# A change to a kernel

A Trainium2 kernel in raw Bass for eight cores. Each change is traced through the code before it is run; then its result is given, and at the end why.

## The inputs

From the reference program:

~~~python
kernel_name = 'mk_recurrent_d1_jaxref_2048_3717c6'
~~~

The reference program's inputs, by name, type and shape, before any split over the cores:

~~~text
L0_attn_x: float32 [4, 4096, 2048]
L0_attn_nu_log: float32 [256]
L0_attn_theta_log: float32 [256]
L0_attn_B_re: float32 [256, 2048]
L0_attn_B_im: float32 [256, 2048]
L0_attn_C_re: float32 [2048, 256]
L0_attn_C_im: float32 [2048, 256]
L0_attn_D: float32 [2048]
L0_ffn_w_router: float32 [2048]
L0_ffn_b_router: float32 []
L0_ffn_norm1_w: float32 [2048]
L0_ffn_wv: float32 [2048, 2048]
L0_ffn_bv: float32 [2048]
L0_ffn_wo: float32 [2048, 2048]
L0_ffn_norm2_w: float32 [2048]
L0_ffn_w_gate: float32 [2048, 5632]
L0_ffn_w_up: float32 [2048, 5632]
L0_ffn_w_down: float32 [5632, 2048]
~~~

## The kernel

This version passes the check below. Parts that the changes do not touch are left out, as marked.

~~~python
import numpy as np
import contextlib
import concourse.bass as bass
import concourse.mybir as mybir
from concourse.bass_utils import run_bass_kernel_spmd
F32 = mybir.dt.float32
BF16 = mybir.dt.bfloat16
U8 = mybir.dt.uint8
AL = mybir.AluOpType
AF = mybir.ActivationFunctionType
D = 2048
NK = 16
T = 2048
TS = 1024
NSUB = 2
FFC = 44
NG = 2
NR = 5
NWT = 32 + 2 * FFC + 3 * NK
L = 512
NCH = T // L
INV_D = float(np.float32(1.0 / D))
TWOPI = float(np.float32(2 * np.pi))
PI = float(np.pi)
C_NU, C_TH, C_MAG, C_COS, C_SIN = 0, 2, 4, 6, 8
C_S1, C_S2 = 10, 12
C_SW = 14
C_GR, C_GIM = 16, 18
C_BS = 20
C_T1, C_GAM = 24, 26
C_WR, C_WI = 28, 30
STARTS = [2, 5, 8, 11, 14, 16, 18, 20]
def stream_tile(w):
    if w < 64:
        return w % 32
    return 32 + (w - 64) % (NWT - 32)
def w_p3(s, e):
    return 32 * s + e
def w_p4(s, d):
    return 32 * s + NK + d
def w_p5(s, j):
    return 64 + (NWT - 32) * s + 2 * j
def w_p6(s, d):
    return 64 + (NWT - 32) * s + 2 * FFC + 3 * d
def unit_bank(u):
    return u % 4 if u < 32 else (u - 32) % 6
def gu_pair(s, n):
    return n % 3 if s == 0 else (n + 2) % 4
def dn_bank(d):
    return 4 if d % 2 == 0 else 0
def hsq_no(s, d):
    return 32 + NK * s + d
def u_units(c):
    return 3 * c if c < NCH else 3 * NCH + 2 * (c - NCH)
def build_nc():
    nc = bass.Bass("TRN2", target_bir_lowering=False)
    xT = nc.dram_tensor("xT", [D, T], F32, kind="ExternalInput")
    xNB = nc.dram_tensor("xNB", [D, T], F32, kind="ExternalInput")
    wst = nc.dram_tensor("wst", [NWT, 128, 2048], F32, kind="ExternalInput")
    Bcat = nc.dram_tensor("Bcat", [128, NK * 512], F32, kind="ExternalInput")
    vparams = nc.dram_tensor("vparams", [128, 64], F32, kind="ExternalInput")
    router_w = nc.dram_tensor("router_w", [128, 16], F32, kind="ExternalInput")
    lru_in = nc.dram_tensor("lru_in", [128, 4], F32, kind="ExternalInput")
    brouter = nc.dram_tensor("brouter", [128, 1], F32, kind="ExternalInput")
    cmask = nc.dram_tensor("cmask", [128, 1], F32, kind="ExternalInput")
    out_d = nc.dram_tensor("out", [D, T], F32, kind="ExternalOutput")
    hsp = nc.dram_tensor("hspill", [D, T], F32)
    rowsp = nc.dram_tensor("rowspill", [2 * NSUB, TS], F32)
    masksp = nc.dram_tensor("maskspill", [NSUB, TS], U8)
    m_bc = nc.alloc_sbuf_tensor("m_bc", [128, T], F32)
    r_bc = nc.alloc_sbuf_tensor("r_bc", [128, T], F32)
    rr1_bc = nc.alloc_sbuf_tensor("rr1_bc", [128, T], F32)
    mask_bc = nc.alloc_sbuf_tensor("mask_bc", [128, T], U8)
    Hbf = nc.alloc_sbuf_tensor("Hbf", [128, 4 * T], BF16)
    vp = nc.alloc_sbuf_tensor("vp", [128, 64], F32)
    small = nc.alloc_sbuf_tensor("small", [128, 32], F32)
    ones_f = nc.alloc_sbuf_tensor("ones_f", [128, 128], F32)
    ones_bf = nc.alloc_sbuf_tensor("ones_bf", [128, 128], BF16)
    negones_bf = nc.alloc_sbuf_tensor("negones_bf", [128, 1], BF16)
    cmask_sb = nc.alloc_sbuf_tensor("cmask_sb", [128, 1], F32)
    br_sb = nc.alloc_sbuf_tensor("br_sb", [128, 1], F32)
    sw_sb = nc.alloc_sbuf_tensor("sw_sb", [128, 16], F32)
    tm = nc.alloc_sbuf_tensor("tm", [128, 80], F32)
    tm_mask = nc.alloc_sbuf_tensor("tm_mask", [128, 8], U8)
    arena = nc.alloc_sbuf_tensor("arena", [128, 164 * 256], F32)
    arena_bf = arena.ap().bitcast(BF16)
    def arF(off_kb, cols):
        return arena[:, off_kb * 256:off_kb * 256 + cols]
    def arB(off_kb, cols):
        return arena_bf[:, off_kb * 512:off_kb * 512 + cols]
    ps = [nc.alloc_psum_tensor("ps%d" % i, [128, 512], F32) for i in range(8)]
    x0 = [arF(4 * k, TS) for k in range(NK)]
    v_pl = [arB(2 * e, TS) for e in range(NK)]
    h2_pl = [arB(32 + 2 * k, TS) for k in range(NK)]
    h1_pl = [arB(64 + 2 * k, TS) for k in range(NK)]
    ff_pl = [arB(2 * j if j < 16 else 96 + 2 * (j - 16) if j < 28 else 64 + 2 * (j - 28), TS)
             for j in range(FFC)]
    xl = [arF(96, TS), arF(100, TS)]
    hr0 = [arF(104, TS), arF(108, TS)]
    accS, accR = arF(104, TS), arF(108, TS)
    rowQ, rowR = arF(112, TS), arF(116, TS)
    xh = [arF(120 + 4 * i, TS) for i in range(4)]
    hsq = [arB(136, TS), arB(138, TS)]
    gx = [arF(136, 512), arF(138, 512)]
    t5 = [arF(140, 512), arF(142, 512)]
    ring = [arB(144 + 4 * i, 2048) for i in range(NR)]
    rms2 = [rr1_bc[:, s * TS:(s + 1) * TS] for s in range(NSUB)]
    hr1 = rr1_bc[:, 0:TS]
    tab = arF(112, 4 * L)
    Rre = [tab[:, 2 * g * L:(2 * g + 1) * L] for g in range(NG)]
    Rim = [tab[:, (2 * g + 1) * L:(2 * g + 2) * L] for g in range(NG)]
    tA, tB = arF(96, 256), arF(97, 256)
    bcat = arB(64, NK * 512)
    up_all = arF(80, 4 * L)
    upl = [up_all[:, i * L:(i + 1) * L] for i in range(4)]
    cpl = [arF(88 + 2 * i, L) for i in range(4)]
    pT = [rr1_bc[:, 0:L], rr1_bc[:, L:2 * L]]
    xc = [arB(120, NK * L), arB(96, NK * L)]
    sqr = [arB(24 + i, L) for i in range(8)]
    nbm, nbr = arF(136, L), arF(138, L)
    xc_buf = [0, 1, 0, 1, 0, 0, 0, 0]
    xc_use = [1, 1, 2, 2, 3, 4, 5, 6]
    es = contextlib.ExitStack()
    def sem(name):
        return es.enter_context(nc.semaphore(name))
    small_in = sem("small_in")
    x0_in = [sem("x0_in%d" % i) for i in range(NK)]
    xl_in = [sem("xl_in0"), sem("xl_in1")]
    xh_in = [sem("xh_in%d" % i) for i in range(4)]
    hr_in = [sem("hr_in0"), sem("hr_in1"), sem("hr_in2")]
    x6_in = [sem("x6_in0"), sem("x6_in1")]
    h6_in = [sem("h6_in0"), sem("h6_in1")]
    w_in = [sem("w_in%d" % i) for i in range(NR)]
    b_in = sem("b_in")
    xc_in = [sem("xc_in0"), sem("xc_in1")]
    tm_in = sem("tm_in")
    row_out = sem("row_out")
    bc_in = sem("bc_in")
    spilled = [sem("spilled%d" % i) for i in range(4)]
    spilled_x0 = sem("spilled_x0")
    stored = [sem("stored0"), sem("stored1")]
    ones_set = sem("ones_set")
    act_set = sem("act_set")
    dve_set = sem("dve_set")
    s2_mm = sem("s2_mm")
    s2_ev = sem("s2_ev")
    acc_rdy = sem("acc_rdy")
# ... lines 148 to 155 left out
    xl_sub = sem("xl_sub")
    h1_rdy = sem("h1_rdy")
    p_mm = sem("p_mm")
    p_ev = sem("p_ev")
    v_rdy = sem("v_rdy")
    hsq_rdy = sem("hsq_rdy")
    hsq_mm = sem("hsq_mm")
    rms_dve = sem("rms_dve")
# ... lines 164 to 180 left out
    ps_free = sem("ps_free")
    sel_rdy = sem("sel_rdy")
    g_rdy = sem("g_rdy")
    ep_done = sem("ep_done")
    def smc(c, w=1):
        return small[:, c:c + w]
    def tensor(E):
        def weights(w):
            E.wait_ge(w_in[w % NR], 16 * (w // NR + 1))
            return ring[w % NR]
        def square_sum(n, bank, first, last):
            E.wait_ge(hsq_rdy, n + 1)
            for q in range(2):
                mm = E.matmul(ps[bank + q][:, :], ones_bf[:, :], hsq[n % 2][:, q * 512:(q + 1) * 512],
                              start=first, stop=last)
            mm.then_inc(hsq_mm, 1)
        def x_sum(s):
            E.wait_ge(acc_rdy, s + 1)
            for q in range(2):
                E.matmul(ps[6 + q][:, :], ones_f[:, :], accS[:, q * 512:(q + 1) * 512],
                         start=True, stop=True).then_inc(sm_mm, 1)
        def u_pair(c, pr):
            buf = xc[xc_buf[c]]
            E.wait_ge(xc_in[xc_buf[c]], 64 * xc_use[c])
            E.wait_ge(u_ev, u_units(c) + (1 if c < NCH else 0) + pr)
            for i in range(2):
                for k in range(NK):
                    p = k * 512 + (pr + 2 * i) * 128
                    mm = E.matmul(ps[6 + i][:, :], bcat[:, p:p + 128], buf[:, k * L:(k + 1) * L],
                                  start=k == 0, stop=k == NK - 1)
            mm.then_inc(u_mm, 1)
        def nb_sums(c):
            buf = xc[xc_buf[c]]
            E.wait_ge(xc_in[xc_buf[c]], 64 * xc_use[c])
            E.wait_ge(u_ev, u_units(c))
            for k in range(NK):
                E.matmul(ps[6][:, :], ones_bf[:, :], buf[:, k * L:(k + 1) * L], start=k == 0, stop=k == NK - 1)
            for k in range(NK):
                E.wait_ge(nsq_rdy, NK * c + k + 1)
                mm = E.matmul(ps[7][:, :], ones_bf[:, :], sqr[k % 8], start=k == 0, stop=k == NK - 1)
                if k < NK - 1:
                    mm.then_inc(nsq_mm, 1)
            mm.then_inc(u_mm, 1)
        def b_sums():
            E.wait_ge(b_in, 16)
            for pl in range(4):
                for k in range(NK):
                    p = k * 512 + pl * 128
                    mm = E.matmul(ps[6][:, pl:pl + 1], bcat[:, p:p + 128], negones_bf[:, :],
                                  start=k == 0, stop=k == NK - 1)
            mm.then_inc(bs_mm, 1)
# ... lines 232 to 236 left out
        for k in range(NK):
            E.wait_ge(x0_in[k], 16)
            for q in range(2):
                mm = E.matmul(ps[2 + q][0:1, :], sw_sb[:, k:k + 1], x0[k][:, q * 512:(q + 1) * 512],
                              start=k == 0, stop=k == NK - 1)
            if k == NK - 1:
# ... lines 243 to 246 left out
        for s in range(NSUB):
            for e in range(NK):
                wt = weights(w_p3(s, e))
                for q in range(2):
# ... lines 251 to 253 left out
                    if u >= 4:
                        E.wait_ge(p_ev, u - 3 if s == 0 else u - 5)
                    for k in range(NK):
                        if e == 0 and q == 0:
                            E.wait_ge(h1_rdy, NK * s + k + 1)
                        mm = E.matmul(ps[unit_bank(u)][:, :], wt[:, k * 128:(k + 1) * 128],
                                      h1_pl[k][:, q * 512:(q + 1) * 512], start=k == 0, stop=k == NK - 1)
# ... lines 261 to 265 left out
                if s == 1 and e < 2:
                    square_sum(hsq_no(0, NK - 2 + e), 6, False, e == 1)
            for d in range(NK):
                wt = weights(w_p4(s, d))
                for q in range(2):
                    u = 64 * s + 32 + 2 * d + q
                    if s == 0 and d == 0:
                        E.wait_ge(p_ev, u - 3)
                    elif s == 0 and d == 2:
                        E.wait_ge(row_cp, 3)
                    else:
                        E.wait_ge(p_ev, u - 5)
                    for e in range(NK):
                        if d == 0:
# ... lines 280 to 292 left out
                if d >= 2:
                    if d == 2 and s == 0:
                        E.wait_ge(row_cp, 4)
                    elif d == 2:
                        E.wait_ge(rms_dve, 1)
                    square_sum(hsq_no(s, d - 2), 6, d == 2, False)
        for s in range(NSUB):
            for j in range(FFC):
                wg = weights(w_p5(s, j))
                if j == 0:
                    E.wait_ge(h2_rdy, NK * (s + 1))
                for q in range(2):
                    n = 2 * j + q
                    bank = 2 * gu_pair(s, n)
                    if s == 0 and n < 3:
                        E.wait_ge(p_ev, 124 + 2 * n)
                    elif s == 0:
                        E.wait_ge(ff_rdy, n - 2)
                    elif n < 2:
                        E.wait_ge(ps_free, 29 + n)
                    elif n < 4:
                        E.wait_ge(ps_free, 29 + n)
                    else:
                        E.wait_ge(ff_rdy, 2 * FFC + n - 3)
                    for k in range(NK):
                        mm = E.matmul(ps[bank][:, :], wg[:, k * 128:(k + 1) * 128],
                                      h2_pl[k][:, q * 512:(q + 1) * 512], start=k == 0, stop=k == NK - 1)
                    mm.then_inc(g_mm, 1)
                if s == 0 and j == 0:
                    square_sum(hsq_no(1, NK - 2), 6, False, False)
                    square_sum(hsq_no(1, NK - 1), 6, False, True)
                if s == 0 and j == 1:
                    E.wait_ge(rms_dve, 2)
                    b_sums()
                if s == 0 and j in STARTS[:NCH]:
                    if j == STARTS[0]:
                        E.wait_ge(bs_ev, 1)
                    nb_sums(STARTS.index(j))
                if s == 0 and j - 1 in STARTS:
                    u_pair(STARTS.index(j - 1), 1)
                wu = weights(w_p5(s, j) + 1)
                for q in range(2):
                    bank = 2 * gu_pair(s, 2 * j + q) + 1
# ... lines 336 to 338 left out
                    mm.then_inc(up_mm, 1)
                if s == 0 and j in STARTS:
                    u_pair(STARTS.index(j), 0)
            for d in range(NK):
                b0 = dn_bank(d)
                for q in range(2):
                    if d >= 2:
                        E.wait_ge(ps_free, 32 * s + 2 * (d - 2) + q + 1)
                    elif d == 0:
                        E.wait_ge(ff_rdy, 2 * FFC * s + 2 * FFC - 1 if s == 0 else 4 * FFC - 2)
                    else:
# ... lines 350 to 369 left out
    def vector(E):
# ... lines 371 to 394 left out
        def mean_of(s):
            for q in range(2):
                cc = s * TS + q * 512
                E.wait_ge(sm_mm, 2 * s + q + 1)
                mm = E.tensor_single_scalar(m_bc[:, cc:cc + 512], ps[6 + q][:, :], INV_D, AL.mult)
            mm.then_inc(m_rdy, 1)
            E.drain()
        M, Q, R = tm[:, 0:8], tm[:, 8:16], tm[:, 16:24]
# ... lines 403 to 423 left out
        def token_mask(s):
            E.wait_ge(tm_root, s + 1)
            E.tensor_tensor(t1, t1, rc, AL.mult)
            E.drain()
            E.tensor_scalar(tm_mask[:, :], t1, br_sb[:, 0:1], 0.0, AL.add, AL.is_gt).then_inc(tm_msk, 1)
        def h1_sub(s, k):
            if s == 0:
                E.tensor_tensor(x0[k], x0[k], m_bc[:, 0:TS], AL.subtract).then_inc(xl_sub, 1)
            else:
                E.wait_ge(xl_in[k % 2], 16 * (NK // 2 + k // 2 + 1))
                E.tensor_tensor(xl[k % 2], xl[k % 2], m_bc[:, TS:2 * TS], AL.subtract).then_inc(xl_sub, 1)
        def rms_of(s):
            E.wait_ge(hsq_mm, hsq_no(s, NK))
            for q in range(2):
                E.tensor_scalar(rms2[s][:, q * 512:(q + 1) * 512], ps[6 + q][:, :], INV_D, 1e-6, AL.mult, AL.add)
            E.drain()
            E.reciprocal(rms2[s][:, 0:512], rms2[s][:, 0:512])
            E.reciprocal(rms2[s][:, 512:1024], rms2[s][:, 512:1024])
            E.drain().then_inc(rms_dve, 1)
        def h2_scale(s, i):
            if s == 1:
                E.wait_ge(hr_in[2], 16 * (i + 1))
                E.tensor_tensor(hr1, hr1, rms2[1], AL.mult).then_inc(h2_tt, 1)
                return
            buf = hr0[i % 2]
            src = x0[NK - 1 - i] if i < 8 else buf
            if i >= 8:
                E.wait_ge(hr_in[i % 2], 16 * ((i - 8) // 2 + 1))
            elif i >= 2:
                E.wait_ge(h2_rdy, i - 1)
            E.tensor_tensor(buf, src, rms2[0], AL.mult).then_inc(h2_tt, 1)
        def table_level(t):
            g, n = t % 2, 2 << (t // 2)
            re, im = Rre[g], Rim[g]
            pre, pim, t1 = smc(C_S1 + g), smc(C_S2 + g), smc(C_T1 + g)
            if t < 2:
                E.memset(re[:, 0:1], 1.0)
                E.memset(im[:, 0:1], 0.0)
                E.tensor_copy(re[:, 1:2], smc(C_COS + g))
                E.tensor_single_scalar(im[:, 1:2], smc(C_SIN + g), -1.0, AL.mult)
                E.drain()
            a, b, c, d = re[:, n - 1:n], im[:, n - 1:n], re[:, 1:2], im[:, 1:2]
            E.tensor_tensor(pre, a, c, AL.mult)
            E.tensor_tensor(t1, b, d, AL.mult)
            E.tensor_tensor(pim, a, d, AL.mult)
            E.drain()
            E.tensor_tensor(pre, pre, t1, AL.subtract)
            E.drain()
            E.tensor_tensor(t1, b, c, AL.mult)
            E.drain()
            E.tensor_tensor(pim, pim, t1, AL.add)
            E.drain()
            sA, sB = tA[:, 0:n], tB[:, 0:n]
            E.tensor_single_scalar(sA, re[:, 0:n], pre, AL.mult)
            E.tensor_single_scalar(sB, im[:, 0:n], pim, AL.mult)
            E.drain()
            E.tensor_tensor(re[:, n:2 * n], sA, sB, AL.subtract)
            E.drain()
            E.tensor_single_scalar(sA, re[:, 0:n], pim, AL.mult)
            E.tensor_single_scalar(sB, im[:, 0:n], pre, AL.mult)
            E.drain()
            E.tensor_tensor(im[:, n:2 * n], sA, sB, AL.add)
            E.drain()
        re_end, im_end = slice(L - 1, 4 * L, 2 * L), slice(2 * L - 1, 4 * L, 2 * L)
        re_one, im_one = slice(1, 4 * L, 2 * L), slice(L + 1, 4 * L, 2 * L)
        def chunk_turn():
            a, b, c, d = tab[:, re_end], tab[:, im_end], tab[:, re_one], tab[:, im_one]
            E.tensor_tensor(smc(C_WR, 2), a, c, AL.mult)
            E.tensor_tensor(smc(C_S1, 2), b, d, AL.mult)
            E.tensor_tensor(smc(C_WI, 2), a, d, AL.mult)
            E.tensor_tensor(smc(C_S2, 2), b, c, AL.mult)
            E.drain()
            E.tensor_tensor(smc(C_WR, 2), smc(C_WR, 2), smc(C_S1, 2), AL.subtract)
            E.tensor_tensor(smc(C_WI, 2), smc(C_WI, 2), smc(C_S2, 2), AL.add)
            E.drain()
            E.tensor_single_scalar(smc(C_WI, 2), smc(C_WI, 2), -1.0, AL.mult)
            E.drain()
        def nb_var_of(c):
            E.wait_ge(u_mm, u_units(c) + 1)
            E.tensor_single_scalar(nbm, ps[6][:, :], INV_D, AL.mult)
            E.drain()
            E.tensor_tensor(pT[0], nbm, nbm, AL.mult)
            E.drain()
            E.scalar_tensor_tensor(nbr, ps[7][:, :], INV_D, pT[0], AL.mult, AL.subtract).then_inc(u_ev, 1)
            E.drain()
            E.tensor_single_scalar(nbr, nbr, 1e-5, AL.add)
            E.drain()
            E.reciprocal(nbr, nbr)
            E.drain().then_inc(nb_var, 1)
# ... lines 513 to 525 left out
        def turn(g):
            ur, ui, cr, ci = upl[2 * g], upl[2 * g + 1], cpl[2 * g], cpl[2 * g + 1]
            E.tensor_tensor(pT[0], ur, Rre[g], AL.mult)
            E.tensor_tensor(cr, ui, Rim[g], AL.mult)
            E.tensor_tensor(pT[1], ur, Rim[g], AL.mult)
            E.tensor_tensor(ci, ui, Rre[g], AL.mult)
            E.drain()
            E.tensor_tensor(cr, pT[0], cr, AL.subtract)
            E.tensor_tensor(ci, pT[1], ci, AL.add)
            E.drain()
# ... lines 536 to 555 left out
        def turn_back(c, g):
            gr, gi = upl[2 * g], upl[2 * g + 1]
            cc = (c % NCH) * L
            hr = Hbf[:, 2 * g * T + cc:2 * g * T + cc + L]
            hi = Hbf[:, (2 * g + 1) * T + cc:(2 * g + 1) * T + cc + L]
            E.scalar_tensor_tensor(cpl[0], gr, smc(C_GAM + g), Rre[g], AL.mult, AL.mult)
            E.scalar_tensor_tensor(cpl[1], gi, smc(C_GAM + g), Rim[g], AL.mult, AL.mult)
            E.scalar_tensor_tensor(cpl[2], gi, smc(C_GAM + g), Rre[g], AL.mult, AL.mult)
            E.scalar_tensor_tensor(cpl[3], gr, smc(C_GAM + g), Rim[g], AL.mult, AL.mult)
            E.drain()
            E.tensor_tensor(hr, cpl[0], cpl[1], AL.add)
            E.tensor_tensor(hi, cpl[3], cpl[2], AL.subtract)
            E.drain()
# ... lines 569 to 574 left out
        for k in range(NK):
            E.wait_ge(x0_in[k], 16)
            if k == 0:
                continue
            E.tensor_tensor(accS, x0[0] if k == 1 else accS, x0[k], AL.add)
            E.drain()
            if k % 2 == 1 and k < 9:
# ... lines 582 to 591 left out
        for s in range(NSUB):
            c0 = s * TS
            for e in range(NK):
                if s == 1 and e == 0:
                    E.wait_ge(bc_in, 96)
                for q in range(2):
                    n = 32 * s + 2 * e + q
                    u = 64 * s + 2 * e + q
                    cc = c0 + q * 512
                    E.wait_ge(p_mm, u + 1)
                    if n >= 2:
                        E.wait_ge(v_rdy, n - 1)
                    E.tensor_tensor(t5[q], ps[unit_bank(u)][:, :], rr1_bc[:, cc:cc + 512],
                                    AL.mult).then_inc(p_ev, 1)
                if s == 0:
                    E.wait_ge(xl_in[e % 2], 16 * (e // 2 + 1))
                    if e == 0:
                        E.tensor_copy(accS, xl[0])
                        E.tensor_single_scalar(accR, xl[0], sw_sb[:, 0:1], AL.mult).then_inc(st_acc, 1)
                    else:
                        E.tensor_tensor(accS, accS, xl[e % 2], AL.add)
                        E.scalar_tensor_tensor(accR, xl[e % 2], sw_sb[:, e:e + 1], accR,
                                               AL.mult, AL.add).then_inc(st_acc, 1)
                    E.drain()
                if s == 1 and e == 2:
                    rms_of(0)
                    E.wait_ge(rms_rdy, 1)
                if s == 1 and e >= 4:
                    table_level(e - 4)
                    h2_scale(0, e - 4)
            if s == 0:
                E.sem_inc(acc_rdy, 1)
            for d in range(NK):
                u = 64 * s + 32 + 2 * d
                if s == 0 and d == 1:
                    mean_of(1)
                if s == 0 and d >= 8:
                    xt = x0[d]
                else:
                    n = d if s == 0 else 8 + d
                    xt = xh[n % 4]
                    E.wait_ge(xh_in[n % 4], 16 * (n // 4 + 1))
                    E.tensor_tensor(xt, xt, m_bc[:, c0:c0 + TS], AL.subtract)
                    E.drain()
                E.tensor_tensor(xt, xt, r_bc[:, c0:c0 + TS], AL.mult)
                E.drain()
                for q in range(2):
                    E.wait_ge(p_mm, u + q + 1)
                    E.tensor_tensor(xt[:, q * 512:(q + 1) * 512], xt[:, q * 512:(q + 1) * 512],
                                    ps[unit_bank(u + q)][:, :], AL.add).then_inc(p_ev, 1)
                if s == 0 and d >= 1:
                    h1_sub(1, d - 1)
                    if d == NK - 1:
                        h1_sub(1, d)
                    if d == 6:
                        token_var(1)
                    if d == 8:
                        token_mask(1)
                if s == 1 and d < 4:
                    h2_scale(0, 12 + d)
                    table_level(12 + d)
                if s == 1 and d == 4:
                    chunk_turn()
        for s in range(NSUB):
            c0 = s * TS
            for j in range(FFC):
                if s == 0 and j in STARTS[:NCH]:
                    nb_var_of(STARTS.index(j))
                for q in range(2):
                    n = 2 * FFC * s + 2 * j + q
                    E.wait_ge(silu_rdy, n + 1)
                    E.wait_ge(up_mm, n + 1)
                    E.tensor_tensor(ff_pl[j][:, q * 512:(q + 1) * 512], t5[q],
                                    ps[2 * gu_pair(s, 2 * j + q) + 1][:, :], AL.mult).then_inc(ff_rdy, 1)
                    if s == 0 and q == 0 and j - 1 in STARTS:
                        turn(1)
                    if s == 0 and q == 0 and j - 2 in STARTS[NCH:]:
                        turn_back(STARTS.index(j - 2), 0)
                if s == 0 and j == 0:
                    rms_of(1)
                if s == 0 and j == 1:
                    E.wait_ge(bs_mm, 1)
                    for pl in range(4):
                        E.tensor_copy(smc(C_BS + [0, 2, 1, 3][pl]), ps[6][:, pl:pl + 1])
                    E.drain().then_inc(bs_ev, 1)
                if s == 0 and j - 1 in STARTS:
                    scan(STARTS.index(j - 1))
                if s == 0 and j - 2 in STARTS[NCH:]:
                    turn_back(STARTS.index(j - 2), 1)
                    if j - 2 == STARTS[-1]:
                        E.sem_inc(h_made, 1)
                if s == 0 and j in STARTS:
                    u_out(STARTS.index(j), 0)
                    turn(0)
                    u_out(STARTS.index(j), 1)
            for d in range(NK):
                b0 = dn_bank(d)
                n = NK * s + d
                x6, h6 = xh[d % 2], xh[2 + d % 2]
                if s == 0 and d >= 1 and d <= 8:
                    if d == 1:
# ... lines 693 to 696 left out
                for q in range(2):
                    cs = slice(q * 512, (q + 1) * 512)
                    cc = c0 + q * 512
                    E.tensor_tensor(gx[q], x6[:, cs], m_bc[:, cc:cc + 512], AL.subtract)
                E.drain()
                for q in range(2):
                    cc = c0 + q * 512
                    E.tensor_tensor(gx[q], gx[q], r_bc[:, cc:cc + 512], AL.mult)
                E.drain()
                for q in range(2):
                    cs = slice(q * 512, (q + 1) * 512)
                    cc = c0 + q * 512
                    E.wait_ge(dn_mm, 6 * (NK * s + d) + 3 * q + 3)
                    E.tensor_tensor(h6[:, cs], h6[:, cs], ps[b0 + q][:, :], AL.add)
                    E.scalar_tensor_tensor(t5[q], gx[q], vp[:, d:d + 1], ps[b0 + 2 + q][:, :],
                                           AL.mult, AL.add).then_inc(ps_free, 1)
                    E.drain()
                    E.copy_predicated(gx[q], mask_bc[:, cc:cc + 512], h6[:, cs]).then_inc(sel_rdy, 1)
                    E.wait_ge(g_rdy, 32 * s + 2 * d + q + 1)
                    E.tensor_tensor(t5[q], t5[q], gx[q], AL.mult)
# ... lines 717 to 720 left out
    def scalar(E):
        def decay_part(step):
            if step == 0:
# ... lines 724 to 729 left out
                E.drain().then_inc(act_set, 1)
            elif step == 1:
                E.wait_ge(dve_set, 1)
                E.activation(smc(C_MAG, 2), smc(C_MAG, 2), AF.Exp, bias=0.0, scale=1.0)
# ... lines 734 to 736 left out
                E.drain()
            elif step == 2:
                E.wait_ge(dve_set, 2)
                E.activation(smc(C_GAM, 2), smc(C_GAM, 2), AF.Sqrt, bias=0.0, scale=1.0).then_inc(act_set, 1)
                E.copy(smc(C_S1, 2), smc(C_TH, 2)).then_inc(act_set, 1)
            else:
# ... lines 743 to 745 left out
                E.drain().then_inc(act_set, 1)
        def square(n, src):
            if n >= 2:
                E.wait_ge(hsq_mm, n - 1)
            E.activation(hsq[n % 2], src, AF.Square, bias=0.0, scale=1.0).then_inc(hsq_rdy, 1)
        def rows_out(row, bank):
            E.copy(row[0:1, 0:512], ps[bank][0:1, :])
            E.copy(row[0:1, 512:1024], ps[bank + 1][0:1, :]).then_inc(row_cp, 1)
        def token_root(s):
            E.wait_ge(tm_var, s + 1)
            E.activation(tm[:, 56:72], tm[:, 56:72], AF.Sqrt, bias=0.0, scale=1.0).then_inc(tm_root, 1)
        def h1_scale(s, k):
            E.wait_ge(xl_sub, NK * s + k + 1)
            if s == 1:
                E.wait_ge(p_mm, 32)
            E.activation(h1_pl[k], x0[k] if s == 0 else xl[k % 2], AF.Identity, bias=0.0,
                         scale=vp[:, 16 + k:16 + k + 1]).then_inc(h1_rdy, 1)
        def hr_load(s, i):
            if s == 0:
                k = NK - 1 - i
                E.wait_ge(spilled[k % 4], 16 * (k // 4 + 1))
                E.wait_ge(h2_rdy, i - 1)
                E.dma_start(out=hr0[i % 2], in_=hsp[k * 128:(k + 1) * 128, 0:TS]).then_inc(hr_in[i % 2], 16)
            else:
                E.wait_ge(spilled[i % 4], 16 * ((8 + i) // 4 + 1))
                E.wait_ge(h2_rdy, NK + i)
                E.dma_start(out=hr1, in_=hsp[i * 128:(i + 1) * 128, TS:2 * TS]).then_inc(hr_in[2], 16)
        def h2_cast(s, i):
            n = NK * s + i
            k = NK - 1 - i if s == 0 else i
            if s == 0 and i == 0:
                E.wait_ge(spilled_x0, 128)
            E.wait_ge(h2_tt, n + 1)
            E.activation(h2_pl[k], hr0[i % 2] if s == 0 else hr1, AF.Identity, bias=0.0,
                         scale=vp[:, 32 + k:32 + k + 1]).then_inc(h2_rdy, 1)
        def nb_square(c, k):
            n = NK * c + k
            buf = xc[xc_buf[c]]
            if k == 0:
                E.wait_ge(xc_in[xc_buf[c]], 64 * xc_use[c])
            if k >= 8:
                E.wait_ge(nsq_mm, (NK - 1) * c + k - 7)
            elif c >= 1:
                E.wait_ge(u_mm, u_units(c - 1) + 1)
            E.activation(sqr[k % 8], buf[:, k * L:(k + 1) * L], AF.Square, bias=0.0, scale=1.0).then_inc(nsq_rdy, 1)
        E.dma_start(out=small[:, 0:4], in_=lru_in.ap()).then_inc(small_in, 16)
        E.dma_start(out=sw_sb[:, :], in_=router_w.ap()).then_inc(small_in, 16)
        E.dma_start(out=vp[:, :], in_=vparams.ap()).then_inc(small_in, 16)
        E.dma_start(out=br_sb[:, :], in_=brouter.ap()).then_inc(small_in, 16)
        E.dma_start(out=cmask_sb[:, :], in_=cmask.ap()).then_inc(small_in, 16)
        E.wait_ge(small_in, 80)
        for k in range(NK):
            if k % 2 == 0 and k < 8:
                decay_part(k // 2)
            E.wait_ge(x0_in[k], 16)
            square(k, x0[k])
        E.wait_ge(r_mm, 1)
        rows_out(rowR, 2)
# ... lines 804 to 809 left out
        for s in range(NSUB):
            for e in range(NK):
                for q in range(2):
                    u = 64 * s + 2 * e + q
                    E.wait_ge(p_ev, u + 1)
                    E.activation(v_pl[e][:, q * 512:(q + 1) * 512], t5[q], AF.Identity,
                                 bias=vp[:, 48 + e:48 + e + 1], scale=1.0).then_inc(v_rdy, 1)
                if s == 0:
                    E.wait_ge(xl_in[e % 2], 16 * (e // 2 + 1))
                    square(NK + e, xl[e % 2])
                if s == 1 and e == 2:
                    E.wait_ge(rms_dve, 1)
# ... lines 822 to 826 left out
            for d in range(NK):
                if s == 0 and d == 1:
                    E.wait_ge(hsq_mm, 2 * NK)
                    rows_out(rowQ, 4)
                if s == 0 and d == 2:
                    E.wait_ge(r_mm, 2)
                    rows_out(rowR, 6)
                E.wait_ge(p_ev, 64 * s + 32 + 2 * d + 2)
                square(hsq_no(s, d), x0[d] if s == 0 and d >= 8 else xh[d % 4])
                if s == 0 and d >= 1:
                    h1_scale(1, d - 1)
                    if d == NK - 1:
                        h1_scale(1, d)
                    if d == 7:
                        token_root(1)
# ... lines 842 to 845 left out
        for s in range(NSUB):
            for j in range(FFC):
                for q in range(2):
                    n = 2 * FFC * s + 2 * j + q
                    E.wait_ge(g_mm, n + 1)
                    if j >= 1:
                        E.wait_ge(ff_rdy, n - 1)
                    elif s == 1:
                        E.wait_ge(ep_done, 31 + q)
                    E.activation(t5[q], ps[2 * gu_pair(s, 2 * j + q)][:, :], AF.Silu, bias=0.0,
                                 scale=1.0).then_inc(silu_rdy, 1)
                if s == 0 and j == 0:
                    E.wait_ge(rms_dve, 2)
                    E.activation(rms2[1], rms2[1], AF.Sqrt, bias=0.0, scale=1.0).then_inc(rms_rdy, 1)
                if s == 0 and j in STARTS[:NCH]:
                    c = STARTS.index(j)
                    for k in range(8, NK):
                        nb_square(c, k)
                    E.wait_ge(nb_var, c + 1)
                    E.activation(nbr, nbr, AF.Sqrt, bias=0.0, scale=1.0).then_inc(nb_root, 1)
                if s == 0 and j + 1 in STARTS[:NCH]:
                    for k in range(8):
                        nb_square(STARTS.index(j + 1), k)
            if s == 0:
                hr_load(1, 0)
# ... lines 871 to 881 left out
    def sync(E):
        def rows_of(t, k, s):
            return t[k * 128:(k + 1) * 128, s * TS:(s + 1) * TS]
        def xl_load(n):
            if n >= NK + 2:
                E.wait_ge(h1_rdy, n - 1)
            elif n >= 2:
                E.wait_ge(st_acc, n - 1)
                E.wait_ge(hsq_rdy, NK + n - 1)
            E.dma_start(out=xl[n % 2], in_=rows_of(xT, n % NK, 1)).then_inc(xl_in[n % 2], 16)
        def xh_load(n):
            if n >= 4:
                E.wait_ge(spilled[n % 4], 16 * (n // 4))
                E.wait_ge(hsq_rdy, (hsq_no(0, n - 4) if n < 12 else hsq_no(1, n - 12)) + 1)
            E.dma_start(out=xh[n % 4], in_=rows_of(xT, n if n < 8 else n - 8, 0 if n < 8 else 1)
                        ).then_inc(xh_in[n % 4], 16)
        def to_tokens(s):
            E.wait_ge(m_rdy, s + 1)
            E.wait_ge(row_cp, 2 * s + 2)
            E.dma_start(out=tm[:, 0:8], in_=m_bc[0:1, s * TS:(s + 1) * TS]).then_inc(tm_in, 16)
            E.dma_start(out=tm[:, 8:16], in_=rowQ[0:1, :]).then_inc(tm_in, 16)
            E.dma_start(out=tm[:, 16:24], in_=rowR[0:1, :]).then_inc(tm_in, 16)
        def to_rows(s):
            E.wait_ge(tm_root, s + 1)
            for i in range(2):
                E.dma_start(out=rowsp[2 * s + i].rearrange("(p j) -> p j", j=8),
                            in_=tm[:, 56 + 8 * i:64 + 8 * i]).then_inc(row_out, 16)
            E.wait_ge(tm_msk, s + 1)
            E.dma_start(out=masksp[s].rearrange("(p j) -> p j", j=8), in_=tm_mask[:, :]).then_inc(row_out, 16)
            E.wait_ge(row_out, 48 * (s + 1))
            cs = slice(s * TS, (s + 1) * TS)
            E.dma_start(out=rr1_bc[:, cs], in_=rowsp[2 * s + 1:2 * s + 2, :].broadcast_to([128, TS])
                        ).then_inc(bc_in, 16)
            E.dma_start(out=r_bc[:, cs], in_=rowsp[2 * s:2 * s + 1, :].broadcast_to([128, TS])
                        ).then_inc(bc_in, 16)
            E.dma_start(out=mask_bc[:, cs], in_=masksp[s:s + 1, :].broadcast_to([128, TS])).then_inc(bc_in, 16)
        for k in range(NK):
            E.dma_start(out=x0[k], in_=rows_of(xT, k, 0)).then_inc(x0_in[k], 16)
        for n in range(2):
            xl_load(n)
        for n in range(3):
            xh_load(n)
        to_tokens(0)
        to_rows(0)
        for n in range(2, NK + 2):
            xl_load(n)
        for s in range(NSUB):
            for d in range(NK):
                if s == 0 and d < 8:
                    xh_load(d + 3)
                elif s == 1 and d + 11 < 24:
                    xh_load(d + 11)
                E.wait_ge(p_ev, 64 * s + 32 + 2 * d + 2)
                if s == 0 and d >= 8:
                    E.dma_start(out=rows_of(hsp, d, s), in_=x0[d]).then_inc(spilled_x0, 16)
                else:
                    E.dma_start(out=rows_of(hsp, d, s), in_=xh[d % 4]).then_inc(spilled[d % 4], 16)
                if s == 0 and d == 4:
                    to_tokens(1)
                if s == 0 and d == 9:
                    to_rows(1)
                if s == 0 and d >= 1 and d + 1 < NK:
                    xl_load(NK + d + 1)
        def x6_load(s, d):
            if NK * s + d >= 2:
                E.wait_ge(ep_done, 2 * (NK * s + d - 2) + 2)
            E.dma_start(out=xh[d % 2], in_=rows_of(xT, d, s)).then_inc(x6_in[d % 2], 16)
        def h6_load(s, d):
            n = NK * s + d
            if n >= 2:
                E.wait_ge(stored[d % 2], 16 * (n // 2))
            E.dma_start(out=xh[2 + d % 2], in_=rows_of(hsp, d, s)).then_inc(h6_in[d % 2], 16)
        E.wait_ge(u_mm, u_units(2 * NCH))
        for i in range(4):
            E.wait_ge(spilled[i], 16 * 6)
        E.wait_ge(spilled_x0, 16 * 8)
        for n in range(2):
            x6_load(0, n)
            h6_load(0, n)
        for n in range(2 * NK):
            s, d = n // NK, n % NK
            E.wait_ge(ep_done, 2 * n + 2)
            E.dma_start(out=rows_of(out_d, d, s), in_=xh[2 + d % 2]).then_inc(stored[d % 2], 16)
            if n + 2 < 2 * NK:
                x6_load((n + 2) // NK, (n + 2) % NK)
# ... lines 967 to 969 left out
    def gpsimd(E):
        def b_load():
            E.wait_ge(p_mm, 96)
            E.dma_start(out=bcat, in_=Bcat.ap()).then_inc(b_in, 16)
        def chunk_load(c):
            buf = xc[xc_buf[c]].rearrange("p (k t) -> p k t", k=NK)
            src = (xNB if c < NCH else xT).ap().rearrange("(k p) t -> p k t", p=128)
            if c == 0:
                for i in range(4):
                    E.wait_ge(spilled[i], 16 * 6)
                E.wait_ge(hsq_rdy, 64)
            elif c == 1:
                E.wait_ge(h2_rdy, NK)
            elif c < 5:
                E.wait_ge(u_mm, u_units(c - 1))
            else:
                E.wait_ge(u_mm, u_units(c))
            cc = (c % NCH) * L
            for i in range(4):
                E.dma_start(out=buf[:, 4 * i:4 * i + 4, :],
                            in_=src[:, 4 * i:4 * i + 4, cc:cc + L]).then_inc(xc_in[xc_buf[c]], 16)
        for w in range(64 + 2 * (NWT - 32)):
            if w >= NR:
                used = w - NR
                i = (used - 64) % (NWT - 32)
                s = (used - 64) // (NWT - 32)
                if used < 64:
                    E.wait_ge(p_mm, 2 * used + 2)
                elif i < 2 * FFC:
                    E.wait_ge(up_mm if i % 2 else g_mm, 2 * (FFC * s + i // 2) + 2)
                else:
                    d, t = (i - 2 * FFC) // 3, (i - 2 * FFC) % 3
                    E.wait_ge(dn_mm, 6 * (NK * s + d) + 3 + t + 1)
                if used == w_p4(1, 8):
                    b_load()
                if used == w_p4(1, 15):
                    chunk_load(1)
                    chunk_load(0)
                for c in range(2, 2 * NCH):
                    if used == w_p5(0, STARTS[c - 2 if c < 5 else c - 1] + 1) + 1:
                        chunk_load(c)
            E.dma_start(out=ring[w % NR], in_=wst[stream_tile(w)]).then_inc(w_in[w % NR], 16)
    with nc.Block() as block:
        block.tensor(tensor)
# ... lines 1014 to 1017 left out
    es.close()
    return nc
_CACHE = {}
def _pack_inputs(inputs):
# ... lines 1022 to 1044 left out
    def col16(v):
        return np.ascontiguousarray(np.asarray(v, f32).reshape(NK, 128).T)
    vparams = np.zeros((128, 64), f32)
    vparams[:, 0:16] = col16(inputs["L0_attn_D"])
# ... lines 1049 to 1065 left out
        m.update(xT=xs, xNB=xnb, cmask=cm)
        in_maps.append(m)
    return in_maps
def kernel(**inputs):
    in_maps = _pack_inputs(inputs)
    if "nc" not in _CACHE:
        _CACHE["nc"] = build_nc()
    nc = _CACHE["nc"]
    res = run_bass_kernel_spmd(nc, in_maps, core_ids=list(range(8)))
    out = np.empty((4, 4096, D), np.float32)
    for c in range(8):
        b, half = c // 2, c % 2
        out[b, half * T:(half + 1) * T, :] = res.results[c]["out"].T
    return out
~~~

## The check

Each version is built for the chip and then run in the instruction-level simulator with its race detector on. The run must end, and the outputs must be finite and agree with the reference within bounds. A version can fail by a data race, a semaphore race, a deadlock, NaN or inf, wrong values, a read of memory that it has not written, or a refusal by the build. The simulator fills memory that was never written with NaN and refuses most reads of bytes that still belong to an earlier tile.

## Change 1, to the kernel above

~~~diff
--- before.py
+++ after.py
@@ -29,7 +29,7 @@
 C_BS = 20
 C_T1, C_GAM = 24, 26
 C_WR, C_WI = 28, 30
-STARTS = [2, 5, 8, 11, 14, 16, 18, 20]
+STARTS = [3, 6, 9, 12, 14, 16, 19, 21]
 def stream_tile(w):
     if w < 64:
         return w % 32
@@ -48,6 +48,10 @@
     return n % 3 if s == 0 else (n + 2) % 4
 def dn_bank(d):
     return 4 if d % 2 == 0 else 0
+def xh_no(s, d):
+    if s == 0:
+        return d if d < 8 else None
+    return None if d in (4, 5) else 8 + d if d < 4 else 6 + d
 def hsq_no(s, d):
     return 32 + NK * s + d
 def u_units(c):
@@ -109,7 +113,7 @@
     tab = arF(112, 4 * L)
     Rre = [tab[:, 2 * g * L:(2 * g + 1) * L] for g in range(NG)]
     Rim = [tab[:, (2 * g + 1) * L:(2 * g + 2) * L] for g in range(NG)]
-    tA, tB = arF(96, 256), arF(97, 256)
+    tA, tB = arF(136, 256), arF(137, 256)
     bcat = arB(64, NK * 512)
     up_all = arF(80, 4 * L)
     upl = [up_all[:, i * L:(i + 1) * L] for i in range(4)]
@@ -132,12 +136,13 @@
     h6_in = [sem("h6_in0"), sem("h6_in1")]
     w_in = [sem("w_in%d" % i) for i in range(NR)]
     b_in = sem("b_in")
-    xc_in = [sem("xc_in0"), sem("xc_in1")]
+    xc_in = [[sem("xc_in%d%d" % (b, i)) for i in range(4)] for b in range(2)]
     tm_in = sem("tm_in")
     row_out = sem("row_out")
     bc_in = sem("bc_in")
     spilled = [sem("spilled%d" % i) for i in range(4)]
     spilled_x0 = sem("spilled_x0")
+    spilled_xl = [sem("spilled_xl0"), sem("spilled_xl1")]
     stored = [sem("stored0"), sem("stored1")]
     ones_set = sem("ones_set")
     act_set = sem("act_set")
@@ -184,6 +189,14 @@
     ep_done = sem("ep_done")
     def smc(c, w=1):
         return small[:, c:c + w]
+    def o_tile(s, d):
+        if xh_no(s, d) is None:
+            return x0[d] if s == 0 else xl[d % 2]
+        return xh[xh_no(s, d) % 4]
+    def spill_sem(s, d):
+        if xh_no(s, d) is None:
+            return (spilled_x0, 128) if s == 0 else (spilled_xl[d % 2], 16)
+        return spilled[xh_no(s, d) % 4], 16 * (xh_no(s, d) // 4 + 1)
     def tensor(E):
         def weights(w):
             E.wait_ge(w_in[w % NR], 16 * (w // NR + 1))
@@ -201,19 +214,21 @@
                          start=True, stop=True).then_inc(sm_mm, 1)
         def u_pair(c, pr):
             buf = xc[xc_buf[c]]
-            E.wait_ge(xc_in[xc_buf[c]], 64 * xc_use[c])
             E.wait_ge(u_ev, u_units(c) + (1 if c < NCH else 0) + pr)
             for i in range(2):
                 for k in range(NK):
+                    if i == 0 and k % 4 == 0:
+                        E.wait_ge(xc_in[xc_buf[c]][k // 4], 16 * xc_use[c])
                     p = k * 512 + (pr + 2 * i) * 128
                     mm = E.matmul(ps[6 + i][:, :], bcat[:, p:p + 128], buf[:, k * L:(k + 1) * L],
                                   start=k == 0, stop=k == NK - 1)
             mm.then_inc(u_mm, 1)
         def nb_sums(c):
             buf = xc[xc_buf[c]]
-            E.wait_ge(xc_in[xc_buf[c]], 64 * xc_use[c])
             E.wait_ge(u_ev, u_units(c))
             for k in range(NK):
+                if k % 4 == 0:
+                    E.wait_ge(xc_in[xc_buf[c]][k // 4], 16 * xc_use[c])
                 E.matmul(ps[6][:, :], ones_bf[:, :], buf[:, k * L:(k + 1) * L], start=k == 0, stop=k == NK - 1)
             for k in range(NK):
                 E.wait_ge(nsq_rdy, NK * c + k + 1)
@@ -321,7 +336,7 @@
                 if s == 0 and j == 0:
                     square_sum(hsq_no(1, NK - 2), 6, False, False)
                     square_sum(hsq_no(1, NK - 1), 6, False, True)
-                if s == 0 and j == 1:
+                if s == 0 and j == 2:
                     E.wait_ge(rms_dve, 2)
                     b_sums()
                 if s == 0 and j in STARTS[:NCH]:
@@ -617,20 +632,23 @@
                     rms_of(0)
                     E.wait_ge(rms_rdy, 1)
                 if s == 1 and e >= 4:
-                    table_level(e - 4)
                     h2_scale(0, e - 4)
+                if s == 1 and e >= 3:
+                    for t in range(2 * (e - 3), 2 * (e - 2)) if e < 6 else [e]:
+                        table_level(t)
             if s == 0:
                 E.sem_inc(acc_rdy, 1)
             for d in range(NK):
                 u = 64 * s + 32 + 2 * d
                 if s == 0 and d == 1:
                     mean_of(1)
-                if s == 0 and d >= 8:
-                    xt = x0[d]
-                else:
-                    n = d if s == 0 else 8 + d
-                    xt = xh[n % 4]
-                    E.wait_ge(xh_in[n % 4], 16 * (n // 4 + 1))
+                xt = o_tile(s, d)
+                n = xh_no(s, d)
+                if s == 1 or n is not None:
+                    if n is None:
+                        E.wait_ge(xl_in[d % 2], 16 * NK + 16)
+                    else:
+                        E.wait_ge(xh_in[n % 4], 16 * (n // 4 + 1))
                     E.tensor_tensor(xt, xt, m_bc[:, c0:c0 + TS], AL.subtract)
                     E.drain()
                 E.tensor_tensor(xt, xt, r_bc[:, c0:c0 + TS], AL.mult)
@@ -649,7 +667,6 @@
                         token_mask(1)
                 if s == 1 and d < 4:
                     h2_scale(0, 12 + d)
-                    table_level(12 + d)
                 if s == 1 and d == 4:
                     chunk_turn()
         for s in range(NSUB):
@@ -669,7 +686,7 @@
                         turn_back(STARTS.index(j - 2), 0)
                 if s == 0 and j == 0:
                     rms_of(1)
-                if s == 0 and j == 1:
+                if s == 0 and j == 2:
                     E.wait_ge(bs_mm, 1)
                     for pl in range(4):
                         E.tensor_copy(smc(C_BS + [0, 2, 1, 3][pl]), ps[6][:, pl:pl + 1])
@@ -763,11 +780,11 @@
         def hr_load(s, i):
             if s == 0:
                 k = NK - 1 - i
-                E.wait_ge(spilled[k % 4], 16 * (k // 4 + 1))
+                E.wait_ge(*spill_sem(0, k))
                 E.wait_ge(h2_rdy, i - 1)
                 E.dma_start(out=hr0[i % 2], in_=hsp[k * 128:(k + 1) * 128, 0:TS]).then_inc(hr_in[i % 2], 16)
             else:
-                E.wait_ge(spilled[i % 4], 16 * ((8 + i) // 4 + 1))
+                E.wait_ge(*spill_sem(1, i))
                 E.wait_ge(h2_rdy, NK + i)
                 E.dma_start(out=hr1, in_=hsp[i * 128:(i + 1) * 128, TS:2 * TS]).then_inc(hr_in[2], 16)
         def h2_cast(s, i):
@@ -781,8 +798,8 @@
         def nb_square(c, k):
             n = NK * c + k
             buf = xc[xc_buf[c]]
-            if k == 0:
-                E.wait_ge(xc_in[xc_buf[c]], 64 * xc_use[c])
+            if k % 4 == 0:
+                E.wait_ge(xc_in[xc_buf[c]][k // 4], 16 * xc_use[c])
             if k >= 8:
                 E.wait_ge(nsq_mm, (NK - 1) * c + k - 7)
             elif c >= 1:
@@ -832,7 +849,7 @@
                     E.wait_ge(r_mm, 2)
                     rows_out(rowR, 6)
                 E.wait_ge(p_ev, 64 * s + 32 + 2 * d + 2)
-                square(hsq_no(s, d), x0[d] if s == 0 and d >= 8 else xh[d % 4])
+                square(hsq_no(s, d), o_tile(s, d))
                 if s == 0 and d >= 1:
                     h1_scale(1, d - 1)
                     if d == NK - 1:
@@ -889,12 +906,17 @@
                 E.wait_ge(st_acc, n - 1)
                 E.wait_ge(hsq_rdy, NK + n - 1)
             E.dma_start(out=xl[n % 2], in_=rows_of(xT, n % NK, 1)).then_inc(xl_in[n % 2], 16)
-        def xh_load(n):
+        def xh_load(s, d):
+            n = xh_no(s, d)
+            if n is None:
+                E.wait_ge(h1_rdy, 2 * NK)
+                E.dma_start(out=xl[d % 2], in_=rows_of(xT, d, s)).then_inc(xl_in[d % 2], 16)
+                return
             if n >= 4:
+                prev = [(t, k) for t in range(2) for k in range(NK) if xh_no(t, k) == n - 4][0]
                 E.wait_ge(spilled[n % 4], 16 * (n // 4))
-                E.wait_ge(hsq_rdy, (hsq_no(0, n - 4) if n < 12 else hsq_no(1, n - 12)) + 1)
-            E.dma_start(out=xh[n % 4], in_=rows_of(xT, n if n < 8 else n - 8, 0 if n < 8 else 1)
-                        ).then_inc(xh_in[n % 4], 16)
+                E.wait_ge(hsq_rdy, hsq_no(*prev) + 1)
+            E.dma_start(out=xh[n % 4], in_=rows_of(xT, d, s)).then_inc(xh_in[n % 4], 16)
         def to_tokens(s):
             E.wait_ge(m_rdy, s + 1)
             E.wait_ge(row_cp, 2 * s + 2)
@@ -919,29 +941,37 @@
             E.dma_start(out=x0[k], in_=rows_of(xT, k, 0)).then_inc(x0_in[k], 16)
         for n in range(2):
             xl_load(n)
-        for n in range(3):
-            xh_load(n)
+        for d in range(3):
+            xh_load(0, d)
         to_tokens(0)
         to_rows(0)
         for n in range(2, NK + 2):
             xl_load(n)
         for s in range(NSUB):
             for d in range(NK):
-                if s == 0 and d < 8:
-                    xh_load(d + 3)
-                elif s == 1 and d + 11 < 24:
-                    xh_load(d + 11)
-                E.wait_ge(p_ev, 64 * s + 32 + 2 * d + 2)
-                if s == 0 and d >= 8:
-                    E.dma_start(out=rows_of(hsp, d, s), in_=x0[d]).then_inc(spilled_x0, 16)
-                else:
-                    E.dma_start(out=rows_of(hsp, d, s), in_=xh[d % 4]).then_inc(spilled[d % 4], 16)
+                if s == 0 and d < 5:
+                    xh_load(0, d + 3)
+                elif s == 0 and d < 8:
+                    xh_load(1, d - 5)
+                elif s == 1 and d < 3:
+                    xh_load(1, [3, 6, 7][d])
+                elif s == 1 and d < 12 and d not in (4, 5):
+                    xh_load(1, d + 5 if d < 4 else d + 4)
+                if s == 1 or d < 8:
+                    E.wait_ge(p_ev, 64 * s + 32 + 2 * d + 2)
+                    E.dma_start(out=rows_of(hsp, d, s), in_=o_tile(s, d)).then_inc(spill_sem(s, d)[0], 16)
                 if s == 0 and d == 4:
                     to_tokens(1)
                 if s == 0 and d == 9:
                     to_rows(1)
                 if s == 0 and d >= 1 and d + 1 < NK:
                     xl_load(NK + d + 1)
+            if s == 0:
+                E.wait_ge(p_ev, 64)
+                for d in range(NK - 1, 7, -1):
+                    E.dma_start(out=rows_of(hsp, d, s), in_=x0[d]).then_inc(spilled_x0, 16)
+                xh_load(1, 4)
+                xh_load(1, 5)
         def x6_load(s, d):
             if NK * s + d >= 2:
                 E.wait_ge(ep_done, 2 * (NK * s + d - 2) + 2)
@@ -952,9 +982,9 @@
                 E.wait_ge(stored[d % 2], 16 * (n // 2))
             E.dma_start(out=xh[2 + d % 2], in_=rows_of(hsp, d, s)).then_inc(h6_in[d % 2], 16)
         E.wait_ge(u_mm, u_units(2 * NCH))
-        for i in range(4):
-            E.wait_ge(spilled[i], 16 * 6)
-        E.wait_ge(spilled_x0, 16 * 8)
+        for d in range(NK):
+            E.wait_ge(*spill_sem(0, d))
+            E.wait_ge(*spill_sem(1, d))
         for n in range(2):
             x6_load(0, n)
             h6_load(0, n)
@@ -975,11 +1005,14 @@
             buf = xc[xc_buf[c]].rearrange("p (k t) -> p k t", k=NK)
             src = (xNB if c < NCH else xT).ap().rearrange("(k p) t -> p k t", p=128)
             if c == 0:
-                for i in range(4):
-                    E.wait_ge(spilled[i], 16 * 6)
+                for d in range(12, 16):
+                    E.wait_ge(*spill_sem(1, d))
                 E.wait_ge(hsq_rdy, 64)
             elif c == 1:
                 E.wait_ge(h2_rdy, NK)
+                E.wait_ge(hsq_rdy, 64)
+                E.wait_ge(*spill_sem(1, 4))
+                E.wait_ge(*spill_sem(1, 5))
             elif c < 5:
                 E.wait_ge(u_mm, u_units(c - 1))
             else:
@@ -987,7 +1020,7 @@
             cc = (c % NCH) * L
             for i in range(4):
                 E.dma_start(out=buf[:, 4 * i:4 * i + 4, :],
-                            in_=src[:, 4 * i:4 * i + 4, cc:cc + L]).then_inc(xc_in[xc_buf[c]], 16)
+                            in_=src[:, 4 * i:4 * i + 4, cc:cc + L]).then_inc(xc_in[xc_buf[c]][i], 16)
         for w in range(64 + 2 * (NWT - 32)):
             if w >= NR:
                 used = w - NR
@@ -1000,11 +1033,12 @@
                 else:
                     d, t = (i - 2 * FFC) // 3, (i - 2 * FFC) % 3
                     E.wait_ge(dn_mm, 6 * (NK * s + d) + 3 + t + 1)
-                if used == w_p4(1, 8):
+                if used == w_p4(1, 14):
                     b_load()
-                if used == w_p4(1, 15):
+                if used == w_p5(0, 0):
+                    chunk_load(0)
+                if used == w_p5(0, 2):
                     chunk_load(1)
-                    chunk_load(0)
                 for c in range(2, 2 * NCH):
                     if used == w_p5(0, STARTS[c - 2 if c < 5 else c - 1] + 1) + 1:
                         chunk_load(c)
~~~

### Trace

1. The diff in order.
 - `STARTS` is shifted to [3, 6, 9, 12, 14, 16, 19, 21].
 - New `xh_no(s, d)` numbers the uses of the four `xh` slots; s=1, d=4 and 5 get `None`.
 - `tA, tB` move from 96/97 KB to 136/137 KB.
 - `xc_in` becomes 2x4 semaphores; `spilled_xl` is added; `o_tile` and `spill_sem` are new.
 - `u_pair`, `nb_sums` and `nb_square` wait per quarter of a chunk.
 - `b_sums` and its copy out of `ps[6]` move from j=1 to j=2.
 - Vector: table levels start at e=3 and end at e=15; P4 uses `o_tile`.
 - Scalar: `hr_load` waits on `spill_sem`; `square` reads `o_tile`.
 - Sync: `xh_load(s, d)`, new load order, `x0` spills moved after the s=0 loop, loads of s=1 d=4, 5 into `xl`.
 - Gpsimd: new waits in `chunk_load` 0 and 1, new positions for `b_load` and both loads.

2. `STARTS` against the arena. Does the last `turn_back` still read `tab` (112 to 120 KB) when `ff_pl` reaches it? `ff_pl[24]` begins at 96+2*8 = 112 KB. The last `turn_back` is at j = 21+2 = 23, and `ff_pl[23]` ends at 112 KB, so the Vector queue finishes with `tab` before j=24. `sqr` is 24 to 32 KB, the bytes of `ff_pl[12..15]`, and chunk 3 now starts at j=12. Vector at j=12 first runs `nb_var_of(3)`, with `E.wait_ge(u_mm, u_units(c) + 1)` = 10, which `nb_sums(3)` gives after its last read of `sqr`. The write of `ff_pl[12]` follows. Closed.

3. `tA`/`tB` at 136 to 138 KB are the bytes of `hsq[0]`. Does the square of use 46, or of 48, meet them? Uses 46 and 47 are read by PE at s=1, e=0 and 1; `rms_of(0)` at e=2 waits `hsq_mm` >= 48 ahead of the first level at e=3. Levels run e=3: 0,1; e=4: 2,3; e=5: 4,5; e=6..15: 6..15, sixteen in all. Use 48 is written by Scalar only after `p_ev` >= 98, which Vector raises after the last level's drain. Both ends are ordered.

4. `xl` as output tile. `xl_load` runs n=0..31, sixteen loads per buffer, so `xl_in` reaches 256; the extra load gives 272 = `16 * NK + 16`. `xh_load(1, 4)` waits `h1_rdy` >= 32, so all `h1_scale` reads of `xl` are over. `chunk_load(1)`, which overwrites 96 to 112 KB, waits for `h2_rdy` 16, `hsq_rdy` 64 and both `spilled_xl`. Ordered.

5. `b_sums` at j=2, `bs_ev` after Vector's j=2, `nb_sums(0)` at j=3 waiting `bs_ev` 1: the order over `ps[6]` is kept. `b_load` at used=62 still waits `p_mm` >= 96, so the `h1_pl` bytes under `bcat` are dead. `chunk_load(0)` at used=64 (w=69) comes before tile 70, which PE needs for j=3, and its waits concern only P4 of s=1; no cycle there.

6. Spills of `x0`: after the s=0 loop, eight DMAs raise `spilled_x0` to 128, which `h2_cast(0, 0)` awaits. Sync's s=0 loop needs only `p_ev`, `h1_rdy`, `hsq_rdy` and its own earlier spills. It completes.

7. Slot numbers for `xh`. s=0: d=0..7 give n=0..7. s=1: d=0..3 give 8..11; d=6..15 give 12..21. Loads in s=0: `xh_load(0, d)` for d=0..2 up front, then d=0..4 issues (0,3)..(0,7), and d=5..7 issues (1,0)..(1,2), n=8..10. At d=5, n=8 waits `spilled[0]` >= 32, from n=0 and n=4; n=4 is spilled at d=4. Met. d=6 and 7 are alike.

8. Loads in s=1, run by hand; the load stands before the spill in each iteration.
 - d=0: (1,3), n=11, needs n=7 spilled. Met.
 - d=1: (1,6), n=12, needs `spilled[0]` >= 48: n=0, 4, 8; n=8 is (1,0), spilled at d=0. Met.
 - d=2: (1,7), n=13, needs (1,1). Met.
 - d=3: `d + 5` = 8, n=14, needs (1,2). Met.
 - d=4, 5: excluded.
 - d=6: `d + 4` = 10, n=16.
 - d=7..11: (1,11)..(1,15).

9. Is (1,9), n=15, loaded anywhere? The list [3, 6, 7], then 8, then 10..15 has no 9, and no other call names it. Vector at s=1, d=9 waits `xh_in[3]` >= 16*(15//4+1) = 64. Slot 3 gets n=3, 7, 11 = 48 before that point; n=19 is (1,13), issued at sync's d=9. So the count could only come from a wrong tile, if sync reached it.

10. Does sync reach it? At d=6, `xh_load(1, 10)` has n=16 and runs `E.wait_ge(spilled[n % 4], 16 * (n // 4))`, that is `spilled[0]` >= 64. The increments are for n=0, 4, 8, 12. n=12 is (1,6), whose spill `E.dma_start(out=rows_of(hsp, d, s), in_=o_tile(s, d))` is issued by sync in this same iteration, after the load. Issued so far: n=0, 4, 8, so 48. Only sync raises `spilled`, through `spill_sem`. Sync therefore waits for its own later instruction, on every schedule.

11. Effect on the others: Vector passes d=6, 7 and 8 (n=12, 13, 14 are loaded), then stops at d=9 on `xh_in[3]`, which stays at 48. `p_ev` stops, PE stops at `p_ev` in P4, and Pool stops on `p_mm`. The left-out part of sync lies after this loop and cannot free it.

12. Weighing: the reuse of `hsq[0]`, `xl` and `sqr` closes with waits. The self-wait in sync at s=1, d=6 and the missing load of d=9 are certain and are met before P5. The forecast is a hang.

Verdict before the run: it deadlocks (chance of passing: 2 in 100).

### Result

The version deadlocked.

~~~text
DeadlockException: Deadlock detected!
simulate(): machine quiescent with 5 timeline(s) still parked — deadlock:
  Core 0: SP waits for an instruction of its own.
  Core 0: SP is stuck at I-17396 (EventSemaphore, just before kernel.py:919): spilled0 (Sem147) is 48 and must be >= 64. SP I-17400 (DMACopy, kernel.py:962) would add 16, but comes 4 instructions after this wait, on the same engine; 2 more instructions would add to it.
  Core 0: DVE is stuck at I-13888 (EventSemaphore, just before kernel.py:652): xh_in3 (Sem122) is 48 and must be >= 64. SP I-17413 (DMACopy, kernel.py:919) would add 16, but comes 17 instructions after I-17396, where SP is stuck.
  Core 0: PE is stuck at I-2489 (EventSemaphore, just before kernel.py:207): hsq_rdy (Sem175) is 57 and must be >= 58. ACT I-16295 (Activation, kernel.py:767) would add 1, but comes 2 instructions after I-16293, where ACT is stuck; 6 more instructions would add to it.
  Core 0: PL is stuck at I-17784 (EventSemaphore, just before kernel.py:1045): p_mm (Sem172) is 120 and must be >= 122. PE I-2509 (Matmult, kernel.py:296) would add 1, but comes 20 instructions after I-2489, where PE is stuck; 7 more instructions would add to it.
  Core 0: ACT is stuck at I-16293 (EventSemaphore, just before kernel.py:767): p_ev (Sem173) is 114 and must be >= 116. DVE I-13894 (TensorTensor, kernel.py:658) would add 1, but comes 6 instructions after I-13888, where DVE is stuck; 13 more instructions would add to it.
~~~

## Trying a fix

Steps 9 and 10 found it: SP's wait at I-17396, `spilled0` 48 against 64, is `xh_load(1, 10)`; its increment is I-17400, SP's own later spill. DVE's `xh_in3` 48 is the missing (1,9). `d + 4` must become `d + 3`, with the bound extended to reach d=15.

~~~diff
--- before.py
+++ after.py
@@ -956,6 +956,6 @@
                 elif s == 1 and d < 3:
                     xh_load(1, [3, 6, 7][d])
-                elif s == 1 and d < 12 and d not in (4, 5):
-                    xh_load(1, d + 5 if d < 4 else d + 4)
+                elif s == 1 and d < 13 and d not in (4, 5):
+                    xh_load(1, d + 5 if d < 4 else d + 3)
                 if s == 1 or d < 8:
                     E.wait_ge(p_ev, 64 * s + 32 + 2 * d + 2)
~~~

Iterations 6 to 12 now load d=9 to 15, n=15 to 21. Use 15 needs (1,3), spilled at d=3; use 16, at iteration 7, needs (1,6), spilled at 6; use 21 needs (1,11), spilled at 11. Each load precedes its spill and final slot counts are unchanged. The remaining risk lies in P5, which the first run never reached: moved chunk loads and `STARTS`. Their printed waits appear closed, so a pass is likely. Chance of passing: 88 in 100.

The patched version passed the check.

The pass confirms that the load order at s=1 now ends; no run isolates the bound from the offset, and the patched version was not run on a chip. The patch cures the fault: each reload waits for a spill issued in an earlier iteration. "final slot counts are unchanged" holds for the spills, but `xh_in3` now ends at 80 where all the failing version's loads give 64. The waits would also allow (1, 9) to be issued at d=4, since (1, 3) is spilled at d=3.

## Why change 1 failed

A queue cannot pass a wait that only its own later instruction satisfies. The rule comes from the code and the message, and a chip would hang too; the Trainium skill's page on debugging hangs lists an unsatisfiable set of semaphore waits as a cause. Before the change, `xh_load(d + 11)` ran three tiles ahead of the spill, so each reload waited for a spill issued at least one iteration earlier, and no tile was skipped.

The trace in hindsight. Step 10 decided it, and step 9 found the unloaded tile (1, 9); both hold. The patched version loads that tile at d=6.

Step 11 is right that DVE stops at d=9 and that `p_ev` stops: it stands at 114, which is 96 plus two for each of d=0 to 8. It is false on PE, which does not stop at `p_ev`. PE passed its `p_ev` waits up to d=11 and stopped in `square_sum`, at `hsq_rdy` 57, needing 58, the square of d=9 that ACT cannot make.

Step 6 is false in saying that the s=0 loop of sync needs only `p_ev`, `h1_rdy`, `hsq_rdy` and its own spills: `to_tokens(1)` and `to_rows(1)` inside it also wait on `m_rdy`, `row_cp`, `tm_root`, `tm_msk` and `row_out`. Its conclusion stands, since the first run reached s=1, d=6. The patched version also carries the moves of `tA`/`tB`, `xl`, `b_sums` and `STARTS` through the check, as the change made them.

To carry over. When a change renumbers buffer slots and a queue both reloads and spills them, list every tile loaded for each loop index and check that the spill each reload waits for is issued earlier on that queue.
